# Setup phase reworked: fixed PSUM bank assignment, key products grouped by chunk and head group over six banks, and a new interleaving plan

A Trainium2 kernel in Tile, reviewed for correctness before it was run.

## The reference

~~~python
import numpy as np
import jax
import jax.numpy as jnp
def _softmax(x, axis=-1):
    return jax.nn.softmax(x, axis=axis)
def _gelu(x):
    return jax.nn.gelu(x, approximate=True)
def _silu(x):
    return jax.nn.silu(x)
def _sigmoid(x):
    return jax.nn.sigmoid(x)
def _layernorm(x, axis=-1, eps=1e-05):
    m = jnp.mean(x, axis=axis, keepdims=True)
    v = jnp.var(x, axis=axis, keepdims=True)
    return (x - m) / jnp.sqrt(v + eps)
def _scatter_add(tgt, idx, src, axis=0):
    return tgt.at[idx].add(src)
def _segment_sum(src, seg, n):
    return jax.ops.segment_sum(src, seg, n)
kernel_name = 'mk_cond_seq_d1_seqx_r2_a43de0'
def setup_inputs(seed: int=0):
    np.random.seed(seed)
    _w = jnp.asarray
    def _rec_inputs():
        import jax
        import jax.numpy as jnp
        _rk = jax.random.key(seed)
        x = 1.648e-05 + 1 * jax.random.normal(jax.random.fold_in(_rk, 1), (16, 512, 512), jnp.float32)
        _lenS = 512 - jax.random.randint(jax.random.fold_in(_rk, 7), (16,), 0, max(1, 512 // 4) + 1, jnp.int32)
        _lenS2 = 512 - jax.random.randint(jax.random.fold_in(_rk, 8), (16,), 0, max(1, 512 // 4) + 1, jnp.int32)
        cond_1024 = 0.00191187 + 0.999416 * jax.random.normal(jax.random.fold_in(_rk, 11), (16, 512), jnp.float32)
        _validS = jnp.arange(512)[None, :] < _lenS[:, None]
        _validS2 = jnp.arange(512)[None, :] < _lenS2[:, None]
        _causal = jnp.tril(jnp.ones((512, 512), dtype=bool))
        mask_BxSxSx11_ik0 = jnp.where(jnp.ones((16, 512, 512, 11), dtype=bool), 0, 1).astype(jnp.int32)
        return (x, cond_1024, mask_BxSxSx11_ik0)
    x, cond_1024, mask_BxSxSx11_ik0 = _rec_inputs()
    def _L0_cond_setup():
        import jax, jax.numpy as jnp
        import numpy as np
        NONGT = 20
        H = 16
        NEG = -9000000000000000.0
        def _gat_attention(self_feat, cond_adj, label_bias, Wq, bq, Wk, bk, Wout, bout):
            B, N, F = self_feat.shape
            ng = min(NONGT, N)
            dh = F // H
            kv = self_feat[:, :ng]
            qh = (self_feat @ Wq.T + bq).reshape(B, N, H, dh)
            kh = (kv @ Wk.T + bk).reshape(B, ng, H, dh)
            aff = jnp.einsum('bnhd,bmhd->bnhm', qh, kh) * (1.0 / np.sqrt(dh))
            mask = cond_adj[:, :, None, :] > 0
            aff = jnp.where(mask, aff, NEG) + label_bias[:, :, None, :]
            w = jax.nn.softmax(aff, axis=-1)
            out_t = jnp.einsum('bnhm,bmf->bnhf', w, kv)
            out = jnp.einsum('bnhf,hgf->bnhg', out_t, Wout) + bout.reshape(H, F // H)
            return out.reshape(B, N, F)
        def _forward(v, q, adj, W_self, b_self, w_bias, b_bias, Wq, bq, Wk, bk, Wout, bout):
            adj_f = adj.astype(jnp.float32)
            exp_v = v
            row_zero = exp_v.sum(-1) == 0
            q_exp = jnp.where(row_zero[..., None], 0.0, q[:, None, :])
            vcq = jnp.concatenate([exp_v, q_exp], axis=-1)
            self_feat = vcq @ W_self.T + b_self
            output = self_feat
            for d in range(2):
                A = adj_f if d == 0 else jnp.swapaxes(adj_f, 1, 2)
                A = A[:, :, :NONGT, :]
                cond = A.sum(-1)
                vb = A @ w_bias + b_bias
                output = output + _gat_attention(self_feat, cond, vb, Wq[d], bq[d], Wk[d], bk[d], Wout[d], bout[d])
            rel = jax.nn.relu(output)
            return exp_v + rel
        key = jax.random.key(seed)
        ks = jax.random.split(key, 8)
        B, N, L, F, Q = (128, 36, 11, 512, 512)
        IN = F + Q
        s = 0.02
        return {'v': jax.random.normal(ks[0], (B, N, F), jnp.float32), 'q': jax.random.normal(ks[1], (B, Q), jnp.float32), 'adj': jax.random.randint(ks[2], (B, N, N, L), 0, 2, jnp.int32), 'W_self': jax.random.normal(ks[3], (F, IN), jnp.float32) * s, 'b_self': jnp.zeros((F,), jnp.float32), 'w_bias': jax.random.normal(ks[4], (L,), jnp.float32) * s, 'b_bias': jnp.zeros((), jnp.float32), 'Wq': jax.random.normal(ks[5], (2, F, F), jnp.float32) * s, 'bq': jnp.zeros((2, F), jnp.float32), 'Wk': jax.random.normal(ks[6], (2, F, F), jnp.float32) * s, 'bk': jnp.zeros((2, F), jnp.float32), 'Wout': jax.random.normal(ks[7], (2, H, F // H, F), jnp.float32) * s, 'bout': jnp.zeros((2, F), jnp.float32)}
    _L0_cond_all = _L0_cond_setup()
    _L0_cond_in = {k: v for k, v in _L0_cond_all.items() if k in ('W_self', 'b_self', 'w_bias', 'b_bias', 'Wq', 'bq', 'Wk', 'bk', 'Wout', 'bout')}
    del _L0_cond_all
    return {'x': x, 'cond_1024': cond_1024, 'mask_BxSxSx11_ik0': mask_BxSxSx11_ik0, 'L0_cond_W_self': _L0_cond_in['W_self'], 'L0_cond_b_self': _L0_cond_in['b_self'], 'L0_cond_w_bias': _L0_cond_in['w_bias'], 'L0_cond_b_bias': _L0_cond_in['b_bias'], 'L0_cond_Wq': _L0_cond_in['Wq'], 'L0_cond_bq': _L0_cond_in['bq'], 'L0_cond_Wk': _L0_cond_in['Wk'], 'L0_cond_bk': _L0_cond_in['bk'], 'L0_cond_Wout': _L0_cond_in['Wout'], 'L0_cond_bout': _L0_cond_in['bout']}
def reference(x, cond_1024, mask_BxSxSx11_ik0, L0_cond_W_self, L0_cond_b_self, L0_cond_w_bias, L0_cond_b_bias, L0_cond_Wq, L0_cond_bq, L0_cond_Wk, L0_cond_bk, L0_cond_Wout, L0_cond_bout):
    import jax
    import jax.numpy as jnp
    def _L0_cond_ref(v, q, adj, W_self, b_self, w_bias, b_bias, Wq, bq, Wk, bk, Wout, bout):
        import jax, jax.numpy as jnp
        import numpy as np
        NONGT = 20
        H = 16
        NEG = -9000000000000000.0
        def _gat_attention(self_feat, cond_adj, label_bias, Wq, bq, Wk, bk, Wout, bout):
            B, N, F = self_feat.shape
            ng = min(NONGT, N)
            dh = F // H
            kv = self_feat[:, :ng]
            qh = (self_feat @ Wq.T + bq).reshape(B, N, H, dh)
            kh = (kv @ Wk.T + bk).reshape(B, ng, H, dh)
            aff = jnp.einsum('bnhd,bmhd->bnhm', qh, kh) * (1.0 / np.sqrt(dh))
            mask = cond_adj[:, :, None, :] > 0
            aff = jnp.where(mask, aff, NEG) + label_bias[:, :, None, :]
            w = jax.nn.softmax(aff, axis=-1)
            out_t = jnp.einsum('bnhm,bmf->bnhf', w, kv)
            out = jnp.einsum('bnhf,hgf->bnhg', out_t, Wout) + bout.reshape(H, F // H)
            return out.reshape(B, N, F)
        def _forward(v, q, adj, W_self, b_self, w_bias, b_bias, Wq, bq, Wk, bk, Wout, bout):
            adj_f = adj.astype(jnp.float32)
            exp_v = v
            row_zero = exp_v.sum(-1) == 0
            q_exp = jnp.where(row_zero[..., None], 0.0, q[:, None, :])
            vcq = jnp.concatenate([exp_v, q_exp], axis=-1)
            self_feat = vcq @ W_self.T + b_self
            output = self_feat
            for d in range(2):
                A = adj_f if d == 0 else jnp.swapaxes(adj_f, 1, 2)
                A = A[:, :, :NONGT, :]
                cond = A.sum(-1)
                vb = A @ w_bias + b_bias
                output = output + _gat_attention(self_feat, cond, vb, Wq[d], bq[d], Wk[d], bk[d], Wout[d], bout[d])
            rel = jax.nn.relu(output)
            return exp_v + rel
        return _forward(v, q, adj, W_self, b_self, w_bias, b_bias, Wq, bq, Wk, bk, Wout, bout)
    x = _L0_cond_ref(x, cond_1024, mask_BxSxSx11_ik0, L0_cond_W_self, L0_cond_b_self, L0_cond_w_bias, L0_cond_b_bias, L0_cond_Wq, L0_cond_bq, L0_cond_Wk, L0_cond_bk, L0_cond_Wout, L0_cond_bout)
    return x
_drawn_inputs = setup_inputs
def setup_inputs(seed=0):
    import zlib
    import numpy as np
    out = dict(_drawn_inputs(seed))
    spreads = {'L0_cond_b_self': (0.0, 0.1),
     'L0_cond_bq': (0.0, 0.1),
     'L0_cond_bk': (0.0, 0.1),
     'L0_cond_bout': (0.0, 0.1)}
    factors = {}
    for name, (base, spread) in spreads.items():
        noise = np.random.default_rng([zlib.crc32(name.encode()), seed]).standard_normal(out[name].shape)
        drawn = base * np.exp(spread * noise) if base else spread * noise
        out[name] = jnp.asarray(drawn.astype(out[name].dtype))
    for name, factor in factors.items():
        out[name] = (out[name] * factor).astype(out[name].dtype)
    return out
~~~

## The kernel before

This version passed the check below.

Parts that the change does not touch are left out, as marked.

~~~python
from contextlib import ExitStack
import concourse.bass as bass
import concourse.tile as tile
from concourse import mybir
from concourse._compat import with_exitstack
F32 = mybir.dt.float32
I32 = mybir.dt.int32
AF = mybir.ActivationFunctionType
ALU = mybir.AluOpType
AX = mybir.AxisListType
P = 128
NEG = -9000000000000000.0
@with_exitstack
def gat_kernel(
    ctx: ExitStack,
    tc: tile.TileContext,
    xT,
    xn,
    xkvT,
    qT,
    adj,
    wsT,
# ... lines 23 to 33 left out
):
    nc = tc.nc
    B, F, N = xT.shape
    NG, L = adj.shape[3], adj.shape[4]
    H, DH = 16, 32
    C = F // P
    HL = P // DH
    NT = N // P
    BM = B * NG
    S = 2 * NG
    W = H * S
    ND = NG - 1
    WD = H * 2 * ND
    R = P // HL
    HN = (N - NG) // 2
    SCALE = float(1.0 / DH**0.5)
    PSUM = bass.MemoryType.PSUM
    DRAM = bass.MemoryType.DRAM
    const = ctx.enter_context(tc.tile_pool(name="const", bufs=1))
    dram = ctx.enter_context(tc.tile_pool(name="dram", bufs=1, space=DRAM))
    load = ctx.enter_context(tc.tile_pool(name="load", bufs=2))
    sfp = ctx.enter_context(tc.tile_pool(name="sfp", bufs=3))
    msk = ctx.enter_context(tc.tile_pool(name="msk", bufs=2))
    ps_s = ctx.enter_context(tc.tile_pool(name="ps_s", bufs=2, space=PSUM))
    acc = {}
    def bank(name, at=None):
        tag = {} if at is None else {"bufs": 1}
        return acc["pool"].tile([P, 512], F32, tag="acc" if at is None else f"acc{at}", name=name, **tag)
    ctx.enter_context(tc.manual_schedule())
    ws_v = const.tile([P, C, F], F32, name="ws_v")
    ws_s = const.tile([P, 4, 2, F // 2], F32, name="ws_s")
    qw = const.tile([P, C, B], F32, name="qw")
    bo = const.tile([P, C], F32, name="bo")
    wb_sb = const.tile([P, L], F32, name="wb_sb")
    bb_sb = const.tile([P, 1], F32, name="bb_sb")
    kvn = const.tile([P, C, BM], F32, name="kvn")
    g0 = const.tile([P, C, WD], F32, name="g0")
    zero = const.tile([P, HL * 2 * DH], F32, name="zero")
    cq_d = dram.tile([B, H, 2, NG], F32, name="cq_d")
    EARLY = 5
    parts_of = ((0, EARLY), (EARLY, B))
    vw_d = [dram.tile([2, C, (hi - lo) * NG, P], F32, name=f"vw_d{lo}") for lo, hi in parts_of]
    bd_d = [dram.tile([C, hi - lo, 32, HL, 2, DH], F32, name=f"bd_d{lo}") for lo, hi in parts_of]
    g_d = dram.tile([C * C, P, B - 2, WD // C], F32, name="g_d")
    g1_d = dram.tile([C * C, P, WD // C], F32, name="g1_d")
    nz_d = dram.tile([B, N], F32, name="nz_d")
# ... lines 80 to 82 left out
    def behind(one, other):
        if other is not None:
            info = mybir.DependencyInfo(mybir.DependencyClass.Sync, mybir.DependencyReason.DATA)
            tc.add_manual_dep(one.ins, other.ins.name, info, reason="loads in turn")
    def load_x(b, ks=range(C), ins=None):
        if ks[0] == 0:
            xs[b] = load.tile([P, C, N], F32, tag="x", name=f"x{b}", bufs=3)
        at = slice(ks[0], ks[-1] + 1)
        behind(nc.sync.dma_start(xs[b][:, at], xT[b].rearrange("(c p) n -> p c n", p=P)[:, at]), ins)
    def load_xn(b, h, ins=None, js=slice(0, 2)):
        if js.start == 0:
            xns[b, h] = load.tile([P, 2, F], F32, tag="xn", name=f"xn{b}_{h}")
        rows = xn[b].rearrange("(p h j) f -> p h j f", h=2, j=2)[:, h]
        behind(nc.sync.dma_start(xns[b, h][:, js], rows[:, js]), ins)
    def load_adj(b, h, ins=None, ts=slice(0, 2)):
        if ts.start == 0:
            adjs[b, h] = load.tile([P, 2, S * L], I32, tag="adj", name=f"adj{b}_{h}", bufs=3)
        a = adj[b, h * 2 * P : (h + 1) * 2 * P].rearrange("(t p) d m l -> p t (d m l)", p=P)
        behind(nc.sync.dma_start(adjs[b, h][:, ts], a[:, ts]), ins)
    def load_cq(b, ins=None):
        cqs[b] = load.tile([P, HL, S], F32, tag="cq", name=f"cq{b}")
# ... lines 104 to 108 left out
    def load_keys(b, ks=range(C), ins=None):
        if ks[0] == 0:
            gs[b] = gp.tile([P, C, WD], F32, tag="g", name=f"g{b}")
# ... lines 112 to 115 left out
    def load_values(b, ins=None):
        vds[b] = gp.tile([P, HL, 2, DH], F32, tag="vd", name=f"vd{b}", bufs=1)
        for c in range(C):
            behind(nc.sync.dma_start(
                vds[b][bass.ts(c, 32)].rearrange("p e i g -> p (e i g)"), bd_d[b >= EARLY][c, b if b < EARLY else b - EARLY].rearrange("r e i g -> r (e i g)")
            ), ins if c == 0 else None)
    def clear_first():
        n = C * EARLY * 32 // P
        nc.gpsimd.dma_start(
            bd_d[0].rearrange("c b r e i g -> (c b r) (e i g)").rearrange("(n p) w -> p n w", p=P),
            zero.unsqueeze(1).to_broadcast([P, n, HL * 2 * DH]),
        )
    def clear_rest(n, ins):
        rows = (B - EARLY) * 8
        to = bd_d[1][n // 2].rearrange("b r e i g -> (b r) (e i g)").rearrange("(n p) w -> p n w", p=rows)
        behind(nc.sync.dma_start(
            to[:, n % 2 * 2 : n % 2 * 2 + 2], zero[:rows].unsqueeze(1).to_broadcast([rows, 2, HL * 2 * DH])
        ), ins)
    def blocks(n):
        found = []
        bb = bd_d[n].rearrange("c b r e i g -> (c b) r e i g")
        vv = vw_d[n].rearrange("d c (b m) (e g) -> d (c b) m e g", m=NG, e=HL)
        for e in range(HL):
            for i in range(2):
                j = (e * S) // 32 + i
                for d in range(2):
                    lo = max(e * S + d * NG, 32 * j)
                    hi = min(e * S + (d + 1) * NG, 32 * j + 32)
                    if lo < hi:
                        m, r = lo - e * S - d * NG, lo - 32 * j
                        found.append((bb[:, r : r + hi - lo, e, i], vv[d, :, m : m + hi - lo, e]))
        return found
    def clears(b):
        at = cleared.count(b)
        cleared.append(b)
        if b in (1, 2, 3) and (b, at) != (1, 0):
            clear_rest(3 * b - 4 + at, done["exp" if at == 1 else "xsum"])
    def spill(n, queue=nc.sync):
        for _ in range(n):
            queue.dma_start(*copies.pop(0))
    def row_sum(b, j):
        if j == 0:
            rss[b] = msk.tile([P, 4], F32, tag="rs", name=f"rs{b}")
        t = xns[b, j // 2]
        nc.scalar.activation(t[:, j % 2], t[:, j % 2], AF.Identity, accum_out=rss[b][:, j : j + 1])
    def row_mask(b, queue=nc.sync):
        t = msk.tile([P, 4], F32, tag="nz4", name=f"nz4_{b}")
        nc.gpsimd.tensor_scalar(t, rss[b], 0.0, 0.0, ALU.is_equal, ALU.is_equal)
        queue.dma_start(nz_d[b].rearrange("(p j) -> p j", j=4), t)
    def load_nz(b, ins=None):
        nzs[b] = load.tile([P, N], F32, tag="nz", name=f"nz{b}")
        behind(nc.sync.dma_start(nzs[b], nz_d[b : b + 1].partition_broadcast(P)), ins)
    def row_sums(b):
        t = rss[b] = load.tile([P, 2, F], F32, tag="xn", name=f"rx{b}")[:, 0]
        nc.gpsimd.tensor_add(t, xs[b][:, 0], xs[b][:, 1])
        for k in range(2, C):
            nc.gpsimd.tensor_add(t, t, xs[b][:, k])
    def row_flags(b):
        ps = bank(f"ps_nz{b}")
        nc.tensor.matmul(ps[:, :N], ones, rss[b], start=True, stop=True)
        nzs[b] = load.tile([P, N], F32, tag="nz", name=f"nz{b}")
        nc.vector.tensor_scalar(nzs[b], ps[:, :N], 0.0, None, ALU.not_equal)
    def weight_sums():
        (a11, a12), (a21, a22) = [[ws_v[:, 2 * j : 2 * j + 2, bass.ts(i, F // 2)] for j in range(2)] for i in range(2)]
        s1, s2, s3, s4 = (ws_s[:, i] for i in range(4))
# ... lines 181 to 183 left out
        nc.gpsimd.tensor_sub(s4, a12, s2)
    def half(l):
        return slice(NG + l * HN, NG + (l + 1) * HN)
    def x_block(b, j, l):
        return xs[b][:, 2 * j : 2 * j + 2, half(l)]
    def x_sum(b, n):
        if b > 0:
            t = xsum.tile([P, 2, HN], F32, tag=f"t{n}", name=f"t{b}_{n}")
        else:
            if n == 1:
                held[0] = sfp.tile([P, C, N], F32, tag="sf", name="t0")
            t = held[0][:, n - 1, : 2 * HN].rearrange("p (k n) -> p k n", k=2)
        sums[b, n] = t
        one, two = {
            1: lambda: (x_block(b, 0, 1), x_block(b, 0, 0)),
            2: lambda: (x_block(b, 1, 1), sums[b, 1]),
            3: lambda: (x_block(b, 1, 1), x_block(b, 0, 1)),
            4: lambda: (x_block(b, 1, 0), sums[b, 2]),
        }[n]()
        done["xsum"] = nc.gpsimd.tensor_sub(t, one, two)
    def product(b, n):
        w, x = {
# ... lines 206 to 212 left out
        }[n]
        x = x()
        if n == 1:
            parts[b, "a"] = [bank(f"ps_a{b}_{i}", i if b else None) for i in range(2)]
        if n == 2:
            parts[b, "d"] = bank(f"ps_d{b}", 2 if b else None)
        if n == 5:
            parts[b, "c"] = bank(f"ps_c{b}", 3 if b else None)
        for i in range(2):
            for k in range(2):
                for a in range(HL):
                    at = i * P + a * R
                    if isinstance(w, tuple):
                        lhs = ws_v[:, 2 * w[1] + k, bass.ds(w[0] * F // 2 + at, R)]
                    else:
                        lhs = ws_s[:, w, k, bass.ds(at, R)]
                    if n in (2, 3, 5):
                        to = parts[b, "d" if n == 2 else "c"][bass.ts(a, R), bass.ts(i, HN)]
                        start = k == 0 if n == 2 else (n, i, k) == (5, 0, 0)
                        stop = k == 1 if n == 2 else (n, i, k) == (3, 1, 1)
                    else:
                        to = parts[b, "a"][i][bass.ts(a, R), :HN]
                        start, stop = (n, k) == (1, 0), (n, k) == (4, 1)
                    nc.tensor.matmul(to, lhs, x[:, k], start=start, stop=stop, skip_group_check=n != 2)
    def partial(b, f, l):
        to = block(b, f, l)
        for i in range(2):
            done["partial"] = nc.vector.scalar_tensor_tensor(
                to[:, i], nzs[b][:, half(l)], qw[:, 2 * f + i, b : b + 1], parts[b, "a"][i][:, :HN],
                ALU.mult, ALU.add,
            )
    def block(b, f, l):
        return sfs[b][:, 2 * f : 2 * f + 2, half(l)]
    def joined(b, key, f, l):
        done["joined"] = nc.vector.tensor_add(
            block(b, f, l), parts[b, key][:, : 2 * HN].rearrange("p (i n) -> p i n", i=2), block(b, f, l)
        )
    def new_self(b):
        sfs[b] = sfp.tile([P, C, N], F32, tag="sf", name=f"sf{b}")
        nc.scalar.copy(sfs[b][:, :, :NG], kvn[:, :, bass.ts(b, NG)])
    def mask_mul(b, h):
        a = adjs[b, h].rearrange("p t (m l) -> p (t m) l", l=L)
        p = prods[b, h] = (msk if h == 0 or b == 0 else xsum).tile(
            [P, 2 * S, L + 1], F32, tag="prod", name=f"prod{b}_{h}", bufs=1
        )
        if b == 0:
# ... lines 259 to 263 left out
    def mask_count(b, h):
        a = adjs[b, h]
        cond = msk.tile([P, 2 * S], F32, tag="cond", name=f"cond{b}_{h}")
        nc.vector.tensor_reduce(cond, a.rearrange("p t (m l) -> p (t m) l", l=L), AX.X, ALU.add)
        nc.gpsimd.tensor_scalar(prods[b, h][:, :, L], cond, 0.0, NEG, ALU.is_le, ALU.mult)
    def mask_sum(b, h):
        add = conds[b, h] = msk.tile([P, 2 * S], F32, tag="add", name=f"add{b}_{h}")
        done["masks"] = nc.vector.tensor_reduce(add, prods.pop((b, h)), AX.X, ALU.add)
        adds[b, h] = msk.tile([P, 2, HL, S], F32, tag="both", name=f"both{b}_{h}")
    def mask_spread(b, h, quarters=range(4)):
        add = conds[b, h]
        for a in quarters:
            for g in range(HL):
                r = bass.ts(g, R)
                done["spread"] = nc.scalar.copy(adds[b, h][bass.ts(a, R), :, g], add[r].rearrange("p (t m) -> p t m", t=2))
    def full_add(b, nt):
        f = fulls[b, nt] = msk.tile([P, H * S], F32, tag="full", name=f"full{b}_{nt}").rearrange(
            "p (g h m) -> p g h m", g=HL, m=S
        )
        shape = [P, HL, HL, S]
        done["full"] = nc.gpsimd.tensor_add(
            f, cqs[b].unsqueeze(1).to_broadcast(shape),
            adds[b, nt // 2][:, nt % 2].unsqueeze(2).to_broadcast(shape),
        )
    def scores(b, nt, g, bank, ks=range(C), onto=None):
        keys = gs[b].rearrange("p c (a w) -> p c a w", a=HL)
        whole = len(ks) == C and onto is None
        if onto is not None:
            nc.tensor.matmul(
                bank[:, : H * NG], onto, fulls[b, nt][:, bass.ts(g, 2)].rearrange("p g h m -> p (g h m)"),
# ... lines 294 to 310 left out
    def weigh(b, nt, ps, between=None):
# ... lines 312 to 316 left out
        nc.vector.tensor_reduce(mx, f, AX.X, ALU.max)
        if between is not None:
            between()
        s = soft.tile(full, F32, tag="s", name=f"s{b}_{nt}", bufs=3)
# ... lines 321 to 325 left out
    def weigh_half(b, nt, bank, s, a):
        f = bank[:, : H * NG].rearrange("p (h m) -> p h m", m=NG)
        mx = soft.tile([P, H], F32, tag="mxh", name=f"mx{b}_{nt}{a}")
        nc.vector.tensor_reduce(mx, f, AX.X, ALU.max)
        nc.vector.tensor_sub(s[:, a], f, mx.unsqueeze(2).to_broadcast([P, H, NG]))
        nc.scalar.activation(s[:, a], s[:, a], AF.Exp)
    def normal_half(b, nt, s, a, engine):
        sm = soft.tile([P, H], F32, tag="smh", name=f"sm{b}_{nt}{a}")
        nc.vector.tensor_reduce(sm, s[:, a], AX.X, ALU.add)
        nc.vector.reciprocal(sm, sm)
        done["half"] = engine.tensor_mul(s[:, a], s[:, a], sm.unsqueeze(2).to_broadcast([P, H, NG]))
    def turn_half(b, nt, s, a):
        nc.vector.transpose(
            wts[b][:, nt, bass.ts(a, W // 2)], s[:, a].rearrange("p h m -> p (h m)")
        )
    def normal(b, nt, s):
        sm = soft.tile([P, 2, H], F32, tag="sm", name=f"sm{b}_{nt}")
# ... lines 343 to 345 left out
    def turn(b, nt, s):
        if nt == 0:
            wts[b] = work.tile([P, NT, W], F32, tag="wt", name=f"wt{b}")
        nc.vector.transpose(wts[b][:, nt], s.rearrange("p a h m -> p (a h m)"))
    def attend(b, banks, tiles=slice(0, NT), start=True, stop=True):
        wt = wts[b][:, tiles].rearrange("p t (g w) -> p (t g) w", g=HL)
        vd = vds[b].rearrange("p e i g -> p (e i g)")
        for first, runs in ((True, ((0, 1, 0), (3, 1, 2), (4, 1, 2), (7, 1, 4))), (False, ((1, 2, 1), (5, 2, 3)))):
            for at, n, j in runs:
                for a in range(HL):
                    r = bass.ts(a, R)
                    nc.tensor.matmul(
                        banks[a][bass.ds(at // 2 * DH, n * DH)].rearrange("p (t n) -> p t n", n=32),
                        vd[r, bass.ds(at * DH, n * DH)], wt[r, :, bass.ts(j, 32)],
                        start=start and first, stop=stop and not first,
                    )
    def finish(b, o, banks):
        for c in range(C):
            done["add", c] = nc.vector.tensor_add(o[:, c], banks[c], sfs[b][:, c])
        for c in range(C):
            nc.scalar.activation(o[:, c], o[:, c], AF.Relu, bias=bo[:, c : c + 1])
    def residual(b, c, o):
        nc.gpsimd.tensor_add(o[:, c], o[:, c], xs[b][:, c])
        outs.append((b, c, o))
    def store():
        for b, c, o in outs:
            nc.sync.dma_start(out[b, bass.ts(c, P)], o[:, c])
        outs.clear()
    with tc.tile_pool(name="setup", bufs=1) as sp, tc.tile_pool(name="ps_acc", bufs=4, space=PSUM) as acc["pool"]:
        wq_sb = sp.tile([P, 2, C, F], F32, name="wq_sb")
        wo_sb = sp.tile([P, 2, C, F], F32, name="wo_sb")
        khD = sp.tile([P, 2 * C, B * ND], F32, name="khD")
        kvT = sp.tile([P, C, BM], F32, name="kvT")
        q_sb = sp.tile([P, C, B], F32, name="q_sb")
        sel = sp.tile([P, B], F32, name="sel")
        bs_sb = sp.tile([P, C], F32, name="bs_sb")
        bk_sb = sp.tile([P, 2, C], F32, name="bk_sb")
        bq_sb = sp.tile([P, 2, C], F32, name="bq_sb")
        bo_sb = sp.tile([P, 2, C], F32, name="bo_sb")
        bqw = sp.tile([P, 2, C], F32, name="bqw")
        bqbd = sp.tile([P, 2, C, DH], F32, name="bqbd")
        ones = sp.tile([P, P], F32, name="ones")
        br_sb = sp.tile([P, F], F32, name="br_sb")
        ws_q = load.tile([P, C, F], F32, tag="x", name="ws_q", bufs=3)
        wk_sb = [sfp.tile([P, C, F], F32, tag="sf", name=f"wk{d}") for d in range(2)]
        with tc.tile_pool(name="setup_k", bufs=1) as sk:
            xkv = sk.tile([P, C, BM], F32, name="xkv")
            nzk = sk.tile([P, BM], F32, name="nzk")
            rsk = sk.tile([P, BM], F32, name="rsk")
            nc.vector.memset(ones, 1.0)
            ps_q = ps_s.tile([P, 2, 512], F32, tag="s", name="ps_q4")
# ... lines 397 to 402 left out
                    out=sel, in_=sel, pattern=[[-1, B]], compare_op=ALU.not_equal, fill=1.0,
                    base=-k * DH, channel_multiplier=1,
                )
            warm = bank("ps_warm")
            for _ in range(7):
                nc.tensor.matmul(warm[:, :P], ones, ones, start=True, stop=True)
            def rows(sb, src, queue=nc.sync):
                queue.dma_start(sb, src.rearrange("(c p) f -> p c f", p=P))
            def kv_rows(k, queue=nc.sync):
                rows(xkv[:, k : k + 1], xkvT[bass.ts(k, P)])
                rows(ws_v[:, k : k + 1], wsT[bass.ts(k, P)], queue)
            kv_rows(0, nc.scalar)
            kv_rows(1, nc.scalar)
            nc.scalar.dma_start(bs_sb, b_self)
            nc.scalar.dma_start(bk_sb, bk)
            nc.sync.dma_start(q_sb, qT)
            rows(ws_q, wsT[F:])
            kv_rows(2)
# ... lines 421 to 423 left out
            for d in range(2):
                rows(wq_sb[:, d], wq[d])
            nc.sync.dma_start(br_sb, b_row.partition_broadcast(P))
            load_x(0)
            nc.sync.dma_start(wb_sb, w_bias.partition_broadcast(P))
            load_adj(0, 0)
            nc.sync.dma_start(bq_sb, bq)
            nc.sync.dma_start(bb_sb, b_bias.partition_broadcast(P))
            nc.sync.dma_start(bo_sb, bout)
            for d in range(2):
                rows(wo_sb[:, d], woT[d])
            load_x(1)
            load_adj(0, 1)
            nc.gpsimd.tensor_add(rsk, xkv[:, 0], xkv[:, 1])
            for k in range(2, C):
                nc.gpsimd.tensor_add(rsk, rsk, xkv[:, k])
            kv_ps = [bank(f"ps_kv{fc}") for fc in range(C)]
            def kv_terms(fc, k):
                nc.tensor.matmul(
                    kv_ps[fc][:, :BM], ws_v[:, k, bass.ts(fc, P)], xkv[:, k],
                    start=(k == 0), stop=(k == C - 1),
                )
            for k in range(2):
                for fc in range(C):
                    kv_terms(fc, k)
            for k in range(C):
                nc.tensor.matmul(
                    ps_q[bass.ds(k * DH, B), 0], q_sb[:, k], ws_q[:, k], start=True, stop=True
                )
            q4 = sk.tile([P, F], F32, name="q4")
            nc.scalar.copy(q4, ps_q[:, 0])
            for fc in range(C):
                kv_terms(fc, 2)
            nc.tensor.matmul(ps_q[:, 1, :BM], ones, rsk, start=True, stop=True)
            nc.vector.tensor_scalar(nzk, ps_q[:, 1, :BM], 0.0, None, ALU.not_equal)
            ps = ps_s.tile([P, 2, 512], F32, tag="s", name="ps_q")
            for c in range(C):
                nc.tensor.matmul(
                    ps[:, c % 2, c // 2 * B : (c // 2 + 1) * B], q4[:, bass.ts(c, P)], sel,
                    start=True, stop=True,
                )
            nc.vector.tensor_copy(
                qw.rearrange("p (i a) b -> p a i b", a=2),
                ps[:, :, : 2 * B].rearrange("p a (i b) -> p a i b", b=B),
            )
            for fc in range(C):
                kv_terms(fc, 3)
            for fc in range(C):
                qp = sk.tile([P, B, NG], F32, tag="qp", name=f"qp{fc}", bufs=4)
                engine = nc.gpsimd if fc else nc.vector
                engine.tensor_mul(
                    qp, nzk.rearrange("p (b m) -> p b m", m=NG),
                    qw[:, fc].unsqueeze(2).to_broadcast([P, B, NG]),
                )
                nc.vector.tensor_add(
                    kvn[:, fc], kv_ps[fc][:, :BM], qp.rearrange("p b m -> p (b m)")
                )
                nc.scalar.activation(kvT[:, fc], kvn[:, fc], AF.Identity, bias=bs_sb[:, fc : fc + 1])
            row_sums(0)
            def key_rows(d, jc):
                ps = bank(f"ps_k{d}{jc}")
                for k in range(C):
                    nc.tensor.matmul(
                        ps[:, :BM], wk_sb[d][:, k, bass.ts(jc, P)], kvT[:, k],
                        start=(k == 0), stop=(k == C - 1),
                    )
                p3 = ps[:, :BM].rearrange("p (b m) -> p b m", m=NG)
                kh0 = msk.tile([P, B], F32, tag="kh0", name=f"kh0{d}{jc}", bufs=4)
                nc.scalar.activation(kh0, p3[:, :, 0], AF.Identity, bias=bk_sb[:, d, jc : jc + 1])
                nc.vector.scalar_tensor_tensor(
                    khD[:, d * C + jc].rearrange("p (b m) -> p b m", m=ND), p3[:, :, 1:],
                    bk_sb[:, d, jc : jc + 1], kh0.unsqueeze(2).to_broadcast([P, B, ND]),
                    ALU.add, ALU.subtract,
                )
            def bias_terms(d, c):
                t = msk.tile([P, H * S], F32, tag="full", name=f"bqt{d}{c}")[:, :F]
                nc.vector.scalar_tensor_tensor(
                    t, wq_sb[:, d, c], 1.0, br_sb, ALU.mult, ALU.mult, accum_out=bqw[:, d, c : c + 1],
                )
            def biases():
                nc.vector.tensor_add(bqw, bqw, bq_sb)
                for hl in range(HL):
                    nc.vector.tensor_scalar(
                        bqbd[bass.ts(hl, DH), :, :, hl], bqw[bass.ts(hl, DH)], SCALE, None, ALU.mult
                    )
                nc.vector.tensor_add(bo, bo_sb[:, 0], bo_sb[:, 1])
                nc.vector.tensor_add(bo, bo, bs_sb)
        with tc.tile_pool(name="setup_g", bufs=4) as sg:
            def bias_scores(d):
                ps = bank(f"ps_c{d}")
                for c in range(C):
                    nc.tensor.matmul(
                        ps[bass.ts(c, DH), : B * ND], bqbd[:, d, c], khD[:, d * C + c],
                        start=True, stop=True,
                    )
                t = stages["c"][:, d, :BM]
                nc.scalar.copy(
                    t.rearrange("p (b m) -> p b m", m=NG)[:, :, 1:],
                    ps[:, : B * ND].rearrange("p (b m) -> p b m", m=ND),
                )
                nc.gpsimd.tensor_add(t, t, bb_sb.to_broadcast([P, BM]))
                for c in range(C):
                    nc.gpsimd.dma_start(
                        cq_d[:, bass.ts(c, HL), d].rearrange("b h m -> h b m"),
                        t[c * DH : c * DH + HL].rearrange("p (b m) -> p b m", m=NG),
                    )
            def values(t, ds, k):
                rows = min(P, BM - t * P)
                if k == 0:
                    held[1 + t // 2] = bank(f"ps_v{t}{ds[0]}")
                ps = held[1 + t // 2]
                for i, d in enumerate(ds):
                    nc.tensor.matmul(
                        ps[bass.ds(i * rows, rows)], kvT[:, k, bass.ds(t * P, rows)], wo_sb[:, d, k],
                        start=(k == 0), stop=(k == C - 1),
                    )
                if k == C - 1:
                    v = msk.tile([P, H * S], F32, tag="full", name=f"v{t}{ds[0]}")[:, :F]
                    nc.vector.tensor_copy(v, ps)
                    for i, d in enumerate(ds):
                        edge = EARLY * NG
                        for n, lo, hi in ((0, 0, edge), (1, edge, rows)) if t == 0 else ((1, 0, rows),):
                            nc.gpsimd.dma_start(
                                vw_d[n][d, :, bass.ds(t * P + lo - n * edge, hi - lo)].rearrange("c r w -> r c w"),
                                v[bass.ds(i * rows + lo, hi - lo)].rearrange("p (c w) -> p c w", c=C),
                            )
            stages = {"c": load.tile([P, 2, F], F32, tag="xn", name="c")}
            nc.gpsimd.memset(stages["c"][:, :, :BM], 0.0)
            HB = B // 2
            def keys(runs):
                pairs = [ps_s.tile([P, 2, 512], F32, tag="s", name=f"ps_g{runs[0]}{i}") for i in range(2)]
                at = 0
                for fc, hg, d, lo, hi in runs:
                    n = (hi - lo) * HB * ND
                    for hl in range(HL):
                        r = bass.ts(hl, DH)
                        nc.tensor.matmul(
                            pairs[hl // 2][:, hl % 2, at : at + n], wq_sb[r, d, hg, bass.ts(fc, P)],
                            khD[r, d * C + hg, lo * HB * ND : hi * HB * ND], start=True, stop=True,
                        )
                    at += n
                at = 0
                for fc, hg, d, lo, hi in runs:
                    n = (hi - lo) * HB * ND
                    if (fc, hg) not in stages:
                        stages[fc, hg] = sg.tile([P, B, HL, 2, ND], F32, tag="st", name=f"st{fc}{hg}")
                    st = stages[fc, hg]
                    for half in range(2):
                        to = st[:, lo * HB : hi * HB, bass.ts(half, 2), d].rearrange("p b h m -> p h b m")
                        of = pairs[half][:, :, at : at + n].rearrange("p h (b m) -> p h b m", m=ND)
                        if half == 0:
                            nc.scalar.activation(to, of, AF.Copy, scale=SCALE)
                        else:
                            nc.vector.tensor_scalar(to, of, SCALE, None, ALU.mult)
                    at += n
                    if d == 1 and hi == 2:
                        to, of = g0[:, fc, bass.ts(hg, WD // C)], st[:, 0].rearrange("p h d m -> p (h d m)")
                        nc.gpsimd.tensor_copy(to, of)
                        nc.sync.dma_start(g1_d[C * fc + hg], st[:, 1].rearrange("p h d m -> p (h d m)"))
                        nc.sync.dma_start(g_d[C * fc + hg], st[:, 2:])
            def block_product(n):
                product(0, n)
                f, args = {
# ... lines 587 to 589 left out
                }[n]
                f(*args)
            steps = {
                "b": [(biases, ())],
                "c": [(bias_scores, (d,)) for d in range(2)],
                "n": [(row_flags, (b,)) for b in range(2)],
                "p": [(block_product, (n,)) for n in (1, 2, 6, 7, 5, 4, 3)],
                "v": [(values, (t, (d,), k)) for t in range(2) for d in range(2) for k in range(C)],
                "w": [(values, (2, (0, 1), k)) for k in range(C)],
            }
            plan = "bvv vvc vvc vvn vv vvw vv vv w w wn p p p p p p p".split()
            halves = [(fc, hg, d, i) for fc in range(C) for hg in range(C) for d in range(2) for i in range(2)]
            bursts = []
            for n in range(0, len(halves), 3):
                runs = []
                for fc, hg, d, i in halves[n : n + 3]:
                    if runs and runs[-1][:3] == (fc, hg, d):
                        runs[-1] = (fc, hg, d, runs[-1][3], i + 1)
                    else:
                        runs.append((fc, hg, d, i, i + 1))
                bursts.append(runs)
            rest = [(d, hg) for hg in range(C) for d in range(2)]
            first = None
            for n, runs in enumerate(bursts):
                for i in range(len(rest)):
                    if i < (4 if n == 0 else 1) or any(fc == 0 and (d, hg) == rest[0] for fc, hg, d, _, _ in runs):
                        key_rows(*rest.pop(0))
                keys(runs)
                if rest:
                    for d in range(2):
                        bias_terms(d, n)
                    continue
                first = n if first is None else first
                for kind in plan[n - first] if n - first < len(plan) else ():
                    f, args = steps[kind].pop(0)
                    f(*args)
                if n == 7:
                    mask_mul(0, 0)
                if n == 8:
                    mask_count(0, 0)
                if n == 10:
                    mask_sum(0, 0)
                    load_cq(0)
                if n == 4:
                    weight_sums()
                if n == 7:
                    clear_first()
                if n == 9:
                    row_sums(1)
                    copies = blocks(0)
                if n > 9:
                    spill(1, nc.gpsimd)
                if n == 11:
                    new_self(0)
                    for i in range(1, 5):
                        x_sum(0, i)
                if 10 < n < 15:
                    mask_spread(0, 0, (n - 11,))
                if n == 15:
                    mask_mul(0, 1)
                if n == 16:
                    mask_count(0, 1)
                if n == 18:
                    full_add(0, 0)
    acc["pool"] = ctx.enter_context(tc.tile_pool(name="ps_loop", bufs=1, space=PSUM))
    soft = ctx.enter_context(tc.tile_pool(name="soft", bufs=2))
    gp = ctx.enter_context(tc.tile_pool(name="gp", bufs=2))
    work = ctx.enter_context(tc.tile_pool(name="work", bufs=2))
    xsum = ctx.enter_context(tc.tile_pool(name="xsum", bufs=1))
    ident = ctx.enter_context(tc.tile_pool(name="one", bufs=1)).tile([P, P], F32, name="ident")
    with tc.manual_schedule():
        def put_self(banks, lo, hi, q):
            nc.tensor.matmul(
                banks[q][:, : (hi - lo) * P], ident, biased[:, q, lo * P : hi * P], start=True, stop=False
            )
        gs[0] = g0
        prev = None
        o = None
        banks = None
        for b in range(B):
            more = b + 1 < B
            if b == 1:
                nc.gpsimd.memset(ident, 0.0)
# ... lines 673 to 676 left out
            for nt in range(NT):
                last = not more
                final = last and nt == NT - 1
                store()
                if nt == 2 and last:
                    load_values(b)
                if final:
                    ps = [bank(f"ps_s{b}_{nt}{g}", g) for g in range(2)]
                else:
                    pair = ps_s.tile([P, 2, 512], F32, tag="s", name=f"ps_s{b}_{nt}")
                    ps = [pair[:, g] for g in range(2)]
                s = None
                if nt == 0:
                    if b == 0:
                        for g in range(2):
                            scores(b, nt, g, ps[g])
                        mask_sum(b, 1)
                    else:
                        mask_mul(b, 1)
                        product(b, 4)
                        for g in range(2):
                            scores(b, nt, g, ps[g], range(2))
                        normal(*prev)
                        partial(b, 1, 0)
                        if more:
                            load_x(b + 1, range(2, 3), done["sum"])
                            load_x(b + 1, range(3, C), done["normal"])
                        for g in range(2):
                            scores(b, nt, g, ps[g], range(2, C))
                        if more:
                            row_mask(b + 1)
                        mask_count(b, 1)
# ... lines 709 to 720 left out
                    if last:
                        biased = work.tile([P, C, N], F32, tag="o", name="biased")
# ... lines 723 to 773 left out
                if nt == 2:
# ... lines 775 to 780 left out
                    if b > 0:
                        banks = [bank(f"ps_o{b - 1}_{q}", q) for q in range(4)]
                        attend(b - 1, banks)
                        o = work.tile([P, C, N], F32, tag="o", name=f"o{b - 1}")
# ... lines 785 to 846 left out
                if final:
                    normal(*prev)
                    o_last = gp.tile([P, C, WD], F32, tag="g", name=f"o{b}")[:, :, :N]
                    pair = ps_s.tile([P, 2, 512], F32, tag="s", name=f"ps_o{b}_0")
# ... lines 851 to 856 left out
                    s = soft.tile(full, F32, tag="s", name=f"s{b}_{nt}", bufs=3)
# ... lines 858 to 870 left out
        pair = ps_s.tile([P, 2, 512], F32, tag="s", name=f"ps_o{b}_0_2")
        rest = [pair[:, q] for q in range(2)]
        rest += [bank(f"ps_o{b}_{q}_2", q - 2) for q in (2, 3)]
        for lo, hi, banks in ((0, NT - 1, most), (NT - 1, NT, rest)):
# ... lines 875 to 877 left out
            attend(b, [t[:, : (hi - lo) * P] for t in banks], slice(lo, hi), False)
        def end(lo, hi, banks, q):
            ns = slice(lo * P, hi * P)
            nc.vector.tensor_max(o_last[:, q, ns], banks[q][:, : (hi - lo) * P], xs[b][:, q, ns])
        def send(queue, c, lo, hi):
            queue.dma_start(out_b[:, c : c + 2, lo * P : hi * P], o_last[:, c : c + 2, lo * P : hi * P])
        for q in range(2):
# ... lines 885 to 897 left out
def kernel(**inputs):
# ... lines 899 to 905 left out
    B, N, F = x.shape
    NG = 20
# ... lines 908 to 929 left out
    for name, a in host.items():
        a = np.ascontiguousarray(a)
        arrays[f"in_{name}"] = a
        args.append(nc.dram_tensor(f"in_{name}", a.shape, mybir.dt.from_np(a.dtype), kind="ExternalInput").ap())
    args.append(nc.dram_tensor("out_T", (B, F, N), F32, kind="ExternalOutput").ap())
# ... lines 935 to 939 left out
~~~

## The change

The setup phase gives up its four rotating accumulator slots for four named banks. Each key burst now covers one whole (fc, hg) pair in one go. It uses both double-bank score tiles plus banks 0 and 1, so evacuation and the g0/g_d stores run once per burst. Other setup work (key rows, bias scores, values, flags, block products of batch 0) shares banks 2 and 3 and, but for the first four key rows, is placed between the 16 bursts by a new plan string. Batch 0's running block sum is packed into one bank so that it fits.

~~~diff
--- before.py
+++ after.py
@@ -170,9 +170,9 @@
         nc.gpsimd.tensor_add(t, xs[b][:, 0], xs[b][:, 1])
         for k in range(2, C):
             nc.gpsimd.tensor_add(t, t, xs[b][:, k])
     def row_flags(b):
-        ps = bank(f"ps_nz{b}")
+        ps = bank(f"ps_nz{b}", 3)
         nc.tensor.matmul(ps[:, :N], ones, rss[b], start=True, stop=True)
         nzs[b] = load.tile([P, N], F32, tag="nz", name=f"nz{b}")
         nc.vector.tensor_scalar(nzs[b], ps[:, :N], 0.0, None, ALU.not_equal)
     def weight_sums():
@@ -212,13 +212,17 @@
             7: (2, lambda: sums[b, 3]),
         }[n]
         x = x()
         if n == 1:
-            parts[b, "a"] = [bank(f"ps_a{b}_{i}", i if b else None) for i in range(2)]
+            if b > 0:
+                parts[b, "a"] = [bank(f"ps_a{b}_{i}", i) for i in range(2)]
+            else:
+                one = bank("ps_a0", 2)
+                parts[b, "a"] = [one[:, bass.ts(i, HN)] for i in range(2)]
         if n == 2:
-            parts[b, "d"] = bank(f"ps_d{b}", 2 if b else None)
+            parts[b, "d"] = bank(f"ps_d{b}", 2 if b else 3)
         if n == 5:
-            parts[b, "c"] = bank(f"ps_c{b}", 3 if b else None)
+            parts[b, "c"] = bank(f"ps_c{b}", 3)
         for i in range(2):
             for k in range(2):
                 for a in range(HL):
                     at = i * P + a * R
@@ -231,9 +235,9 @@
                         start = k == 0 if n == 2 else (n, i, k) == (5, 0, 0)
                         stop = k == 1 if n == 2 else (n, i, k) == (3, 1, 1)
                     else:
                         to = parts[b, "a"][i][bass.ts(a, R), :HN]
-                        start, stop = (n, k) == (1, 0), (n, k) == (4, 1)
+                        start, stop = (n, k) == (1, 0) and (b > 0 or i == 0), (n, k) == (4, 1)
                     nc.tensor.matmul(to, lhs, x[:, k], start=start, stop=stop, skip_group_check=n != 2)
     def partial(b, f, l):
         to = block(b, f, l)
         for i in range(2):
@@ -370,9 +374,9 @@
     def store():
         for b, c, o in outs:
             nc.sync.dma_start(out[b, bass.ts(c, P)], o[:, c])
         outs.clear()
-    with tc.tile_pool(name="setup", bufs=1) as sp, tc.tile_pool(name="ps_acc", bufs=4, space=PSUM) as acc["pool"]:
+    with tc.tile_pool(name="setup", bufs=1) as sp, tc.tile_pool(name="ps_acc", bufs=1, space=PSUM) as acc["pool"]:
         wq_sb = sp.tile([P, 2, C, F], F32, name="wq_sb")
         wo_sb = sp.tile([P, 2, C, F], F32, name="wo_sb")
         khD = sp.tile([P, 2 * C, B * ND], F32, name="khD")
         kvT = sp.tile([P, C, BM], F32, name="kvT")
@@ -402,9 +406,9 @@
                 nc.gpsimd.affine_select(
                     out=sel, in_=sel, pattern=[[-1, B]], compare_op=ALU.not_equal, fill=1.0,
                     base=-k * DH, channel_multiplier=1,
                 )
-            warm = bank("ps_warm")
+            warm = bank("ps_warm", 3)
             for _ in range(7):
                 nc.tensor.matmul(warm[:, :P], ones, ones, start=True, stop=True)
             def rows(sb, src, queue=nc.sync):
                 queue.dma_start(sb, src.rearrange("(c p) f -> p c f", p=P))
@@ -436,9 +440,9 @@
             load_adj(0, 1)
             nc.gpsimd.tensor_add(rsk, xkv[:, 0], xkv[:, 1])
             for k in range(2, C):
                 nc.gpsimd.tensor_add(rsk, rsk, xkv[:, k])
-            kv_ps = [bank(f"ps_kv{fc}") for fc in range(C)]
+            kv_ps = [bank(f"ps_kv{fc}", fc) for fc in range(C)]
             def kv_terms(fc, k):
                 nc.tensor.matmul(
                     kv_ps[fc][:, :BM], ws_v[:, k, bass.ts(fc, P)], xkv[:, k],
                     start=(k == 0), stop=(k == C - 1),
@@ -480,9 +484,9 @@
                 )
                 nc.scalar.activation(kvT[:, fc], kvn[:, fc], AF.Identity, bias=bs_sb[:, fc : fc + 1])
             row_sums(0)
             def key_rows(d, jc):
-                ps = bank(f"ps_k{d}{jc}")
+                ps = bank(f"ps_k{d}{jc}", 2 + d)
                 for k in range(C):
                     nc.tensor.matmul(
                         ps[:, :BM], wk_sb[d][:, k, bass.ts(jc, P)], kvT[:, k],
                         start=(k == 0), stop=(k == C - 1),
@@ -499,19 +503,21 @@
                 t = msk.tile([P, H * S], F32, tag="full", name=f"bqt{d}{c}")[:, :F]
                 nc.vector.scalar_tensor_tensor(
                     t, wq_sb[:, d, c], 1.0, br_sb, ALU.mult, ALU.mult, accum_out=bqw[:, d, c : c + 1],
                 )
-            def biases():
-                nc.vector.tensor_add(bqw, bqw, bq_sb)
-                for hl in range(HL):
+            def biases(i):
+                if i == 0:
+                    nc.vector.tensor_add(bqw, bqw, bq_sb)
+                for hl in (2 * i, 2 * i + 1):
                     nc.vector.tensor_scalar(
                         bqbd[bass.ts(hl, DH), :, :, hl], bqw[bass.ts(hl, DH)], SCALE, None, ALU.mult
                     )
-                nc.vector.tensor_add(bo, bo_sb[:, 0], bo_sb[:, 1])
-                nc.vector.tensor_add(bo, bo, bs_sb)
+                if i == 1:
+                    nc.vector.tensor_add(bo, bo_sb[:, 0], bo_sb[:, 1])
+                    nc.vector.tensor_add(bo, bo, bs_sb)
         with tc.tile_pool(name="setup_g", bufs=4) as sg:
             def bias_scores(d):
-                ps = bank(f"ps_c{d}")
+                ps = bank(f"ps_c{d}", 2)
                 for c in range(C):
                     nc.tensor.matmul(
                         ps[bass.ts(c, DH), : B * ND], bqbd[:, d, c], khD[:, d * C + c],
                         start=True, stop=True,
@@ -529,9 +535,9 @@
                     )
             def values(t, ds, k):
                 rows = min(P, BM - t * P)
                 if k == 0:
-                    held[1 + t // 2] = bank(f"ps_v{t}{ds[0]}")
+                    held[1 + t // 2] = bank(f"ps_v{t}{ds[0]}", 2 + ds[0])
                 ps = held[1 + t // 2]
                 for i, d in enumerate(ds):
                     nc.tensor.matmul(
                         ps[bass.ds(i * rows, rows)], kvT[:, k, bass.ds(t * P, rows)], wo_sb[:, d, k],
@@ -549,39 +555,41 @@
                             )
             stages = {"c": load.tile([P, 2, F], F32, tag="xn", name="c")}
             nc.gpsimd.memset(stages["c"][:, :, :BM], 0.0)
             HB = B // 2
-            def keys(runs):
-                pairs = [ps_s.tile([P, 2, 512], F32, tag="s", name=f"ps_g{runs[0]}{i}") for i in range(2)]
-                at = 0
-                for fc, hg, d, lo, hi in runs:
-                    n = (hi - lo) * HB * ND
+            def keys(fc, hg):
+                n = HB * ND
+                pairs = [ps_s.tile([P, 2, 512], F32, tag="s", name=f"ps_g{fc}{hg}{i}") for i in range(2)]
+                more = [bank(f"ps_h{fc}{hg}{i}", i) for i in range(2)]
+                for i in range(3):
                     for hl in range(HL):
                         r = bass.ts(hl, DH)
+                        d, lo, hi, at = ((0, 0, 2, 0), (1, 0, 1, 2), (1, 1, 2, 0))[(i - hl % 2) % 3]
+                        if lo == 1:
+                            to = more[hl // 2][:, bass.ts(hl % 2, n)]
+                        else:
+                            to = pairs[hl // 2][:, hl % 2, at * n : (at + hi - lo) * n]
                         nc.tensor.matmul(
-                            pairs[hl // 2][:, hl % 2, at : at + n], wq_sb[r, d, hg, bass.ts(fc, P)],
-                            khD[r, d * C + hg, lo * HB * ND : hi * HB * ND], start=True, stop=True,
+                            to, wq_sb[r, d, hg, bass.ts(fc, P)], khD[r, d * C + hg, lo * n : hi * n],
+                            start=True, stop=True,
                         )
-                    at += n
-                at = 0
-                for fc, hg, d, lo, hi in runs:
-                    n = (hi - lo) * HB * ND
-                    if (fc, hg) not in stages:
-                        stages[fc, hg] = sg.tile([P, B, HL, 2, ND], F32, tag="st", name=f"st{fc}{hg}")
-                    st = stages[fc, hg]
+                st = sg.tile([P, B, HL, 2, ND], F32, tag="st", name=f"st{fc}{hg}")
+                for d, lo, hi in ((0, 0, 2), (1, 0, 1), (1, 1, 2)):
                     for half in range(2):
                         to = st[:, lo * HB : hi * HB, bass.ts(half, 2), d].rearrange("p b h m -> p h b m")
-                        of = pairs[half][:, :, at : at + n].rearrange("p h (b m) -> p h b m", m=ND)
+                        if lo == 1:
+                            of = more[half][:, : 2 * n].rearrange("p (h b m) -> p h b m", h=2, m=ND)
+                        else:
+                            of = pairs[half][:, :, 2 * d * n : 2 * d * n + (hi - lo) * n]
+                            of = of.rearrange("p h (b m) -> p h b m", m=ND)
                         if half == 0:
                             nc.scalar.activation(to, of, AF.Copy, scale=SCALE)
                         else:
                             nc.vector.tensor_scalar(to, of, SCALE, None, ALU.mult)
-                    at += n
-                    if d == 1 and hi == 2:
-                        to, of = g0[:, fc, bass.ts(hg, WD // C)], st[:, 0].rearrange("p h d m -> p (h d m)")
-                        nc.gpsimd.tensor_copy(to, of)
-                        nc.sync.dma_start(g1_d[C * fc + hg], st[:, 1].rearrange("p h d m -> p (h d m)"))
-                        nc.sync.dma_start(g_d[C * fc + hg], st[:, 2:])
+                to, of = g0[:, fc, bass.ts(hg, WD // C)], st[:, 0].rearrange("p h d m -> p (h d m)")
+                nc.gpsimd.tensor_copy(to, of)
+                nc.sync.dma_start(g1_d[C * fc + hg], st[:, 1].rearrange("p h d m -> p (h d m)"))
+                nc.sync.dma_start(g_d[C * fc + hg], st[:, 2:])
             def block_product(n):
                 product(0, n)
                 f, args = {
                     1: (partial, (0, 0, 0)), 2: (joined, (0, "d", 0, 0)), 6: (partial, (0, 0, 1)),
@@ -589,68 +597,54 @@
                     3: (joined, (0, "c", 0, 1)),
                 }[n]
                 f(*args)
             steps = {
-                "b": [(biases, ())],
+                "b": [(biases, (i,)) for i in range(2)],
                 "c": [(bias_scores, (d,)) for d in range(2)],
+                "k": [(key_rows, (d, hg)) for hg in range(C) for d in range(2)],
+                "m": [(bias_terms, (d, c)) for c in range(C) for d in range(2)],
                 "n": [(row_flags, (b,)) for b in range(2)],
                 "p": [(block_product, (n,)) for n in (1, 2, 6, 7, 5, 4, 3)],
                 "v": [(values, (t, (d,), k)) for t in range(2) for d in range(2) for k in range(C)],
                 "w": [(values, (2, (0, 1), k)) for k in range(C)],
             }
-            plan = "bvv vvc vvc vvn vv vvw vv vv w w wn p p p p p p p".split()
-            halves = [(fc, hg, d, i) for fc in range(C) for hg in range(C) for d in range(2) for i in range(2)]
-            bursts = []
-            for n in range(0, len(halves), 3):
-                runs = []
-                for fc, hg, d, i in halves[n : n + 3]:
-                    if runs and runs[-1][:3] == (fc, hg, d):
-                        runs[-1] = (fc, hg, d, runs[-1][3], i + 1)
-                    else:
-                        runs.append((fc, hg, d, i, i + 1))
-                bursts.append(runs)
-            rest = [(d, hg) for hg in range(C) for d in range(2)]
-            first = None
-            for n, runs in enumerate(bursts):
-                for i in range(len(rest)):
-                    if i < (4 if n == 0 else 1) or any(fc == 0 and (d, hg) == rest[0] for fc, hg, d, _, _ in runs):
-                        key_rows(*rest.pop(0))
-                keys(runs)
-                if rest:
-                    for d in range(2):
-                        bias_terms(d, n)
-                    continue
-                first = n if first is None else first
-                for kind in plan[n - first] if n - first < len(plan) else ():
+            plan = "mk mk mk mk mmvvvn mmvvv bvvv bvvv vvc vvc ww ww pp pn pp pp".split()
+            bursts = [(fc, hg) for hs in ((0, 1), (2, 3)) for fc in range(C) for hg in hs]
+            def gap(kinds):
+                for kind in kinds:
                     f, args = steps[kind].pop(0)
                     f(*args)
+            gap("kkkk")
+            for n, (fc, hg) in enumerate(bursts):
+                keys(fc, hg)
+                gap(plan[n])
+                if n == 3:
+                    weight_sums()
+                if n == 5:
+                    row_sums(1)
+                if n == 6:
+                    mask_mul(0, 0)
+                    clear_first()
                 if n == 7:
-                    mask_mul(0, 0)
+                    mask_count(0, 0)
                 if n == 8:
-                    mask_count(0, 0)
-                if n == 10:
+                    copies = blocks(0)
                     mask_sum(0, 0)
-                    load_cq(0)
-                if n == 4:
-                    weight_sums()
-                if n == 7:
-                    clear_first()
+                if 8 < n < 15:
+                    spill(2, nc.gpsimd)
                 if n == 9:
-                    row_sums(1)
-                    copies = blocks(0)
-                if n > 9:
-                    spill(1, nc.gpsimd)
-                if n == 11:
                     new_self(0)
                     for i in range(1, 5):
                         x_sum(0, i)
-                if 10 < n < 15:
-                    mask_spread(0, 0, (n - 11,))
-                if n == 15:
+                if 8 < n < 13:
+                    mask_spread(0, 0, (n - 9,))
+                if n == 11:
+                    load_cq(0)
+                if n == 12:
                     mask_mul(0, 1)
-                if n == 16:
+                if n == 13:
                     mask_count(0, 1)
-                if n == 18:
+                if n == 14:
                     full_add(0, 0)
     acc["pool"] = ctx.enter_context(tc.tile_pool(name="ps_loop", bufs=1, space=PSUM))
     soft = ctx.enter_context(tc.tile_pool(name="soft", bufs=2))
     gp = ctx.enter_context(tc.tile_pool(name="gp", bufs=2))
~~~

## The check

The check is the build for the chip, then a run in the instruction-level simulator with its race detector on. The run must end, and the outputs must be finite and agree with the reference within bounds. The ways it can end:

A. it passes
B. a data race: two accesses to the same memory (SBUF, PSUM or DRAM) that nothing orders, a PSUM bank conflict among them
C. a semaphore race: a wait that different increments can meet, or an increment or clear that is not ordered with a wait and can change what the wait sees
D. deadlock or hang: instructions wait on each other for ever, whether the build finds the cycle, the simulator stops, or the run times out
E. NaN or inf turns up in an output or on the way
F. wrong values: finite, but they differ from the reference by more than the check allows
G. a read of memory that was never written or still holds another tile's data, or an access out of bounds
H. the build refuses the kernel: no space, an operand or instruction that the hardware rules do not allow, or a check of the builder such as low-precision accumulation
I. the chip stops the program with an error

## The review, before the run

**PSUM space.** `ps_s` takes 2 x 2 banks. `ps_acc` now has tags acc0 to acc3 with one slot each. Every setup call of `bank` that is shown passes an index, so no fifth "acc" tag appears. The total is 8 banks.

**Bank lifetimes.** With single slots, a tile opened before its predecessor's last use could deadlock.
- acc0 and acc1 hold `kv_ps[0]` and `kv_ps[1]`, then only `more[0]` and `more[1]`, evacuated inside each burst.
- acc2 and acc3 start with warm and `kv_ps`, then the key rows (`2 + d`), which end at n=3.
- n=4: values(0,d0) opens acc2; row_flags(0) opens and ends in acc3.
- n=5: acc2 closes; values(0,d1) opens acc3.
- n=6: acc3 closes; values(1,d0) opens acc2, which closes at n=7.
- n=8: values(1,d1) opens acc3 while bias_scores(0) uses acc2.
- n=9: acc3 closes, then bias_scores(1) uses acc2.
- n=10 and 11: "ww" uses acc2.
- n=12: product 1 opens `ps_a0` in acc2; product 2 uses acc3 and is read by `joined`.
- n=13: product 6, then row_flags(1) in acc3.
- n=14 and 15: products 7, 5, 4, 3, with `ps_c0` in acc3.

No tile is opened over one with uses still to come.

**Plan counts.** There are 16 bursts and 16 plan words. Counts are k 4+4=8, m 8, v 16, n 2, b 2, c 2, w 4, p 7. Each list empties exactly.

**Order of data.** Bursts 0 to 7 need khD for hg 0 and 1, supplied by `gap("kkkk")`. hg 2 and 3 are ready after n=3 and first used at n=8. The bias terms end at n=5, before `biases` at n=6 and 7, which precede bias_scores at n=8 and 9. `load_cq` comes at n=11. Spread ends at n=12 and full_add is at n=14. `vw_d[0]` is complete at n=6. `blocks(0)` yields 12 copies, and six bursts spill two each.

**Key products.** n = 8*19 = 152.
- d=0 fills columns 0..304 of its pair bank, and the first half of d=1 fills 304..456.
- The second half of d=1 goes to `more` at 0..152 or 152..304.
- The reads use the same ranges, and `st` is fully written before its copy and stores.

**Two row tiles in one bank.** This place deserves the least trust. `more[0]` is written by hl=0 and hl=1, and the Trainium skill's "PSUM" page says different row tiles must not write one bank at once. The rotation `(i - hl % 2) % 3` puts hl=1 there at i=0 and hl=0 at i=2. Between them each row tile has other work: hl=0 runs 304 then 152 columns first, while hl=1 finishes after 152. Matmuls also start and end in order, so the writes do not overlap. Both have start and stop set, so the second clear loses only bits, not data.

**Packed `ps_a0`.** i=0 uses columns 0..246 and i=1 uses 246..492. Only `(n, k) == (1, 0)` with i == 0 starts. Its clear covers the bank in each quadrant, so i=1's first matmul overwrites and later ones accumulate. `ps_c` already worked this way. Two DVE reads in `partial` face product 6's writes to the same bank. Both halves belong to one tile, and dependencies are tracked per bank, so PE waits for both.

**Other slots.**
- "xn": rx0, c, rx1; row_flags(0) at n=4 precedes row_sums(1) at n=5.
- "sf": wk0 is free after n=3, before `t0` at n=9.
- "prod": mask_sum(0,0) at n=8 precedes mask_mul(0,1) at n=12.
- "st": four slots, drained by stores earlier in the sync order.

**ACT and DVE.** They evacuate different banks: half 0 goes to ACT, half 1 to DVE. In key_rows the DVE read needs `kh0`, so it follows ACT's read.

**Numerics.** The sums and their terms are unchanged.

Chances: A 87, B 4, C 1, D 3, E 0.5, F 2, G 1, H 1, I 0.5.
Forecast: A.

## The result

The version failed with a data race.

~~~text
PsumBankConflict: PSUM bank conflict (core 0): PE WRITE(ps_h000_274) and the earlier PE WRITE(ps_h000_274) both use PSUM bank 5, partitions 0-31, and nothing orders them: the earlier instruction is PE instruction #50 and engine PE is only synchronized with PE instructions through #40. PSUM collision: two Tensor Engine matmuls from different row tiles (stationary operands at SBUF partitions 32 and 0, tiling mode 32x128) write the same PSUM bank quadrant (partitions 0-127 and 0-127) without ordering. The PE array runs different row tiles of one tiling mode concurrently; on trn2 this is NRT error 1004 (PSUM_COLLISION) at 4 or more fp32 columns per matmul and silently wrong sums at 1-2 columns. Order the two with a semaphore wait, or put them on different banks. (neuron-cc's scheduler fences such pairs, in a pass concourse does not run; Tile serializes the accesses to each PSUM bank.)
Prior Instruction I-277 :  PE Matmult wait:S[DMAHW7_49]>=32 out=[dt.float32@ps_h000_274_set+152:[[512, 128], [1, 152]]] in=[dt.float32@khD_99_set+79192:[[2432, 32], [1, 152]], dt.float32@wq_sb_97_set+133120:[[4096, 32], [1, 128]]] start_tensor_calc=True stop_tensor_calc=True tile_size=(32, 128) tile_position=(32, 0) 
Current Instruction I-284 :  PE Matmult out=[dt.float32@ps_h000_274_set:[[512, 128], [1, 152]]] in=[dt.float32@khD_99_set+1368:[[2432, 32], [1, 152]], dt.float32@wq_sb_97_set+2048:[[4096, 32], [1, 128]]] start_tensor_calc=True stop_tensor_calc=True tile_size=(32, 128) tile_position=(0, 0) 
~~~

## Why

The fault is in `keys`. `r = bass.ts(hl, DH)` slices both operands at partitions 32·hl, so each `hl` is a different row tile of the PE array. The new target `to = more[hl // 2][:, bass.ts(hl % 2, n)]` sends `hl` 0 and 1 to one PSUM bank, and `hl` 2 and 3 to another. The columns are disjoint, but the bank and all four quadrants are shared. No line in the loop makes one of these matmuls wait for the other.

The message can be counted out. The index `(i - hl % 2) % 3` selects entry `(1, 1, 2, 0)` for `hl` 1 at i=0 and for `hl` 0 at i=2. With four matmuls per `i`, these are the second and ninth of the burst. I-277 and I-284 are seven apart, which fits.

The name `ps_h000` is fc=0, hg=0, tile 0, so this is the first burst. The output offsets are 152 and 0, that is columns 152..304 and 0..152. The `khD` offset 1368 is 4·304+152: d=1, hg=0, second half. The tile positions are (32, 0) and (0, 0).

The PE numbers agree too, if the left-out lines add no matmul. There are 7 warm matmuls, 8 kv terms, 4 for `ps_q4`, 4 kv terms, 1 for the row sums, 4 for `qw` and 4 kv terms, making 32. Four key rows of 4 matmuls add 16, making 48. The second matmul of the burst is then #50, the prior instruction. #40 is the last matmul of `key_rows(1, 0)`, whose result in `khD` I-284 reads. The natural reading is that the wait for the readers of `ps_k10`, before `key_rows(1, 1)` reuses acc3, carried PE's knowledge up to #40. No wait covers #50.

The rotation only puts distance between the two writes. On a queue that overlaps row tiles, distance is not an order. The old code had no such pair inside a burst: `pairs[hl // 2][:, hl % 2, at : at + n]` gave each `hl` its own bank. `attend` does the same with `banks[a]`.

`more[1]` has the same pair, `hl` 3 at i=0 and `hl` 2 at i=2, and every later burst repeats both. The run stopped at the first.

No repair is shown. A small one, not run, makes the `hl` 0 matmul at i=2 wait on the semaphore of the `hl` 1 matmul from i=0, and likewise `hl` 2 on `hl` 3. The helper `behind` shows the form, a Sync dependency that makes `one.ins` wait for `other.ins`. Such a wait is a real order and not a way of quieting the check. Whether Tile emits it between two PE instructions is not shown.

Giving each row tile its own banks does not fit while one burst covers a whole pair. One row tile needs 608 columns, hence two banks, and four need all eight, while the key rows, values and flags still need banks 2 and 3. Going back to three halves per burst in `pairs` alone (456 columns per bank) is the layout that passed.

The plan string, the bank numbers of the other setup work, the split of `biases` and the packed `ps_a0` have nothing to do with this message. Whether they are sound is not settled, because the run ended before most of them. The evidence also does not settle why Tile put no wait between the two writes, though the message says Tile serializes the accesses to each bank.

## On a chip

Such a pair can do harm: the Trainium skill's "PSUM" page says that simultaneous writes from different row tiles to one bank and quadrant are left to software to prevent, and reports error 1004 from four fp32 columns per matmul; these write 152. Whether these two would meet in time on a chip is not shown, since matmuls of both row tiles lie between them.

## The review in hindsight

The review found the exact place, recalled the rule, and then closed the suspicion wrongly. The failing step is: "hl=0 runs 304 then 152 columns first, while hl=1 finishes after 152. Matmuls also start and end in order, so the writes do not overlap."

Two things there were not checked. First, a duration was taken for an order. The check asks for a wait, and the loop between the two matmuls contains none. Starting and ending in order does not exclude overlap: the Trainium skill's "TensorE: Matmul & The Clock Gate" page shows row tiles starting about 4 ns apart and running together while still completing in order.

Second, the count assumed that both row tiles start together. The operands already hinted otherwise: the first `hl` 0 matmul reads `wq_sb` at d=0 and the first `hl` 1 matmul reads it at d=1, and these are two separate loads. The message shows I-277 waiting on a DMA semaphore. If it waits long enough, the 304 columns are already spent and only 152 stand against 152.

Comparing `more[hl // 2]` with the old `pairs[hl // 2][:, hl % 2` and with `banks[a]` in `attend` would have shown that in both of those places the kernel gives every row tile its own bank.

## What to carry to other kernels

When a change packs outputs into fewer PSUM banks, list for each bank the start partition of the stationary operand of every matmul that writes it. Two different row tiles of one tiling mode in one bank and quadrant need a wait or an explicit drain between them, or separate banks. Disjoint columns, issue order and other matmuls placed in between do not count as an order.
